# A change to a kernel

A Trainium2 kernel in raw Bass. Each change is traced through the code before it is run; then its result is given, and at the end why.

## The inputs

From the reference program:

~~~python
kernel_name = 'mk_seq_postln_d2_jaxref_r8_73c77d'
~~~

The reference program's inputs, by name, type and shape:

~~~text
L0_attn_x: float32 [16, 256, 128]
L0_attn_w_qkv: float32 [128, 384]
L0_attn_w_out: float32 [128, 128]
L0_ffn_gate_w: float32 [128, 8]
L0_ffn_gate_b: float32 [8]
L0_ffn_w1: float32 [8, 128, 256]
L0_ffn_b1: float32 [8, 256]
L0_ffn_w2: float32 [8, 256, 128]
L0_ffn_b2: float32 [8, 128]
L1_attn_w_in: float32 [384, 128]
L1_attn_b_in: float32 [384]
L1_attn_w_out: float32 [128, 128]
L1_attn_b_out: float32 [128]
L1_ffn_gate_w: float32 [15, 128]
L1_ffn_fc1_w: float32 [15, 256, 128]
L1_ffn_fc1_b: float32 [15, 256]
L1_ffn_geglu_mult: float32 [15, 128]
L1_ffn_fc2_w: float32 [15, 128, 128]
L1_ffn_fc2_b: float32 [15, 128]
L1_ffn_s_fc1_w: float32 [512, 128]
L1_ffn_s_fc1_b: float32 [512]
L1_ffn_s_geglu_mult: float32 [256]
L1_ffn_s_fc2_w: float32 [128, 256]
L1_ffn_s_fc2_b: float32 [128]
~~~

## The kernel

This version passes the check below. Parts that the changes do not touch are left out, as marked.

~~~python
from contextlib import ExitStack
import concourse.bass as bass
from concourse import mybir
F32 = mybir.dt.float32
BF16 = mybir.dt.bfloat16
U32 = mybir.dt.uint32
I32 = mybir.dt.int32
ALU = mybir.AluOpType
ACT = mybir.ActivationFunctionType
AX = mybir.AxisListType
NB = 16
T = 256
D = 128
NH = 16
HD = D // NH
NA = 2 * NB
SCALE = float(HD) ** -0.5
E0, E1 = 8, 15
EXPERTS = (E0, E1)
TOPK = (2, 3)
# ... lines 21 to 30 left out
NQK = 4
DMA = 16
# ... lines 33 to 52 stand in the diff
    return 1 if q >= 2 * NB - 2 else 2 * (q % 2)
def group_of(q):
    for g, (L, b0, n) in enumerate(GROUP):
        if q // NB == L and b0 <= q % NB < b0 + n:
            return g
def page_group(n):
    g = 0
    while g + 1 < len(GROUP) and n >= FIRST_PAGE[g + 1]:
        g += 1
    return g
def page_chunk(n):
# ... lines 64 to 69 stand in the diff
C1_FROM = len([1 for g, _, _ in CHUNK if g < len(GROUPS[0])])
def w_slot(n):
    m = n - F1_FROM
# ... lines 73 to 76 left out
def y_slot(c):
    return c % RY, c // RY
WCOLS = (5 * D + 2, 4 * D + 2)
W_B = (4 * D, 2 * D)
W_2 = (2 * D, 2 * D + 2)
W_B2 = (4 * D + 2, 3 * D + 2)
# ... lines 83 to 93 stand in the diff
C_GW = C_BV + 1
NCOLS = C_GW + E0 + E1
# ... lines 96 to 98 left out
RW, RX, RT, RH, RG, RY, RC = 4, 3, 3, 3, 2, 4, 2
RW1, RX1 = 7, 8
TAB_PIECES = [(e, min(e + 2, E1)) for e in range(0, E1, 2)]
X_PIECES = ((0, 2), (2, 4), (4, 8), (8, 16))
# ... lines 103 to 116 left out
def shared_y_bank(b):
    return ("N", "T1")[b % 2]
PRM = {"l_stack": 6.92, "l_max": (8.35, 7.31), "l_x": (1.9, 4.76), "l_w": (8.38, 3.27), "l_y": (4.27, 2.1),
       "period": (43.36, 60.53, 36.87), "first": (27.05, 14.59, 83.66, 49.95), "lag_s": (0.85, 16.54, 46.08, 152.24),
       "step_s": (0.0, 0.43, 9.36, 2.4), "lag_t": (39.76, 135.78, 276.09, 59.46), "step_t": (4.32, 3.24, 5.81, 3.56),
# ... lines 122 to 129 stand in the diff
       "qk1": (272.0, 267.21, 209.85), "max1": (2.53, 66.98, 79.89), "wv1": (363.12, 174.54),
       "pj1": (294.2, 21.72, 136.16, 135.96), "rt1": (21.92, 10.13, 0.0, 4.68, 26.42, 0.0, 300.06),
       "shift": (-56.57, -51.66, -18.12, -8.61, -49.07, 8.03, 58.14, -60.0, -17.44, -37.71, -54.24, -22.61, -50.33, 10.91, 45.55, 2.64, -14.85, 24.97, -37.15, -25.9, -59.03, -23.31, -28.38, 20.52, -12.67, -60.0, -12.28, -29.66, 11.75, -60.0, -42.47, -19.0),
       "ld": (46.54, 197.42, 48.59, 72.66, 5.67), "clear": (43.37, 1.44), "comb": 47.6}
def plan():
    steps = {}
    def add(due, on, busy, tail, name, *x, after=(), bank=None, frees=None):
        steps[(name,) + x] = (due, on, busy * (PRM["pe"] if on == "PE" else 1.0), tail, after, bank, frees)
    P = PRM["period"]
    N0 = len(GROUPS[0])
    def norm(kind, q, t, after):
        last = kind == 1 and q >= NB
# ... lines 142 to 146 left out
    def attention(a, t):
        L, b = a // NB, a % NB
        ph = a // 8
        qk, mx, wv, pj, rt = [PRM[k + ("", "1")[L]] for k in ("qk", "max", "wv", "pj", "rt")]
# ... lines 151 to 200 left out
        add(t + rt[0], "PE", 0.42, 0.25, "logits", a, after=[("x_T2_keep", a), ("route_diff", a - 4), ("route_hot", a - 4)], bank="N")
        add(t + rt[1], "DVE", 0.9, 0.1, "route_top", a, after=[("logits", a)], frees="N")
        add(t + rt[2], "POOL", 0.42, 0.1, "route_diff", a, after=[("route_top", a), ("route_weight", a - 4)])
# ... lines 204 to 213 stand in the diff
        L = GROUP[g][0]
        pages = chunk_pages(c)
        rw, rx = ((RW, RX), (RW1, RX1))[L]
        C0 = (0, C1_FROM)[L]
# ... lines 218 to 224 stand in the diff
            add(t, "ACT", 0.4, 0.1, "page_T_keep", n, after=[("page_T", n), ("fc1", n - RT)], frees=x_bank(n))
            add(t + PRM["pg"][0], "PE", 0.87, 0.25, "fc1", n, after=[("page_T_keep", n), ("w_load", n), ("fc2", n - RH), ("activate", n - RG),
# ... lines 227 to 232 left out
            stored = [("page_store", c - RY)]
# ... lines 234 to 237 left out
    def shared(b, t):
        for u in range(2):
            add(t + u, "PE", 0.87, 0.25, "shared_fc1", b, u, after=[("x_T2_keep", NB + b), ("shared_act", b - 2, u), ("weigh_V", NA - 1, BURSTS - 1)], bank=shared_bank(b, u))
            add(t + u + 1.0, "ACT", 0.49, 0.1, "shared_gelu", b, u,
# ... lines 242 to 264 stand in the diff
        for i in range(n):
            q = q0 + i
            for blk in range(2):
# ... lines 268 to 274 stand in the diff
            if L:
                add(due_combine + gap * i + 11.0, "SP", 0.44, 2.2, "store_out", q, after=[("normalise", 1, q)])
# ... lines 277 to 284 left out
    for k, (lo, hi) in enumerate(TAB_PIECES):
# ... lines 286 to 290 left out
    routed = [attention(a, starts[a]) for a in range(NA)]
# ... lines 292 to 296 left out
    for g in range(N0, len(GROUP)):
        r = routed[NB + GROUP[g][1] + GROUP[g][2] - 1]
        step, i = PRM["f1_step"][g - N0], g - N0
# ... lines 300 to 308 left out
def lay_out(steps):
# ... lines 310 to 317 left out
    for key, (_, _, _, _, after, _, _) in steps.items():
        need = [k for k in set(after) if k in steps]
# ... lines 320 to 329 left out
    while len(order) < len(steps):
        best = None
        for on, queue in can_go.items():
# ... lines 333 to 337 left out
            if begins:
                first = min(begins.values())
                due, key = min((steps[k][0], k) for k, at in begins.items() if at <= first + PRM["wait"][ENGINES.index(on)])
# ... lines 341 to 343 left out
        at, key = best
        _, on, busy, tail, _, bank, frees = steps[key]
# ... lines 346 to 352 left out
        done = at + busy + tail
# ... lines 354 to 370 left out
        self.sem, self.per = sem, per
    def at(self, i, n):
        return i * self.per + n
    def all(self, i):
        return (i + 1) * self.per
def build(nc, x_in, xT_in, cols_in, rows_in, bmat_in, wqk_in, wvo_in, w0_in, w1_in, w2_in, b2_in, sw1_in, out):
    ctx = ExitStack()
    with ctx:
        def sb(name, shape, dt=F32):
            return ctx.enter_context(nc.sbuf_tensor(name, shape, dt))
        def dram(name, shape, dt=F32):
            return nc.dram_tensor(name, shape, dt, kind="Internal").ap()
        def signal(name, per=1):
            return Signal(ctx.enter_context(nc.semaphore(name)), per)
        X = sb("X", [D, 2 * NB, D])
        xG1 = sb("xG1", [D, NB, T])
        xG0 = sb("xG0", [D, 2, T])
        xT = sb("xT", [D, 2, T])
# ... lines 389 to 403 left out
        ix = sb("ix", [D, 4, 2, 8], U32)
        lg = [sb(f"lg{L}", [D, 4, 2, EXPERTS[L]]) for L in range(2)]
# ... lines 406 to 429 stand in the diff
        xpT = sb("xpT", [D, RT, T])
        hT = sb("hT", [D, RH, 2, T])
        gl = sb("gl", [D, RG, T])
        yb = [sb(f"yb{i}", [D, 2, 2, D]) for i in range(RY)]
        G = [sb(f"G{i}", [D, 2, 3, D]) for i in range(RC)]
        cols = sb("cols", [D, NCOLS])
        rows = sb("rows", [D, NROWS])
        bmat = sb("bmat", [D, 8 * D], BF16)
# ... lines 438 to 444 left out
        zeros = sb("zeros", [D, T])
# ... lines 446 to 450 left out
        def w_of(n):
            ring, i, _ = w_slot(n)
            return W[:, i, :] if ring == 0 else qk_words[:, i * WCOLS[1]:(i + 1) * WCOLS[1]]
        def x_of(c):
            ring, i, _ = x_slot(c)
# ... lines 456 to 463 left out
        xs = [dram(f"xs{i}", (XS_PAGES[i] * PAGE, D)) for i in range(2)]
        yd = [dram(f"yd{g}", (PAGES[g] * PAGE, D)) for g in range(NG)]
# ... lines 466 to 468 left out
        bank = {n: ctx.enter_context(nc.psum_tensor(f"bank_{n}", [D, 2 * T], F32)) for n in BANKS[4:]}
# ... lines 470 to 473 left out
        ones = bmat[:, D:2 * D]
# ... lines 475 to 479 left out
        fill_sem = signal("filled")
# ... lines 481 to 489 left out
        mult_in = signal("mult_in")
# ... lines 491 to 496 stand in the diff
        qk_ps = signal("qk_ps")
# ... lines 498 to 535 left out
        diffed = signal("diffed", 2)
# ... lines 537 to 551 stand in the diff
        pT_kept = signal("pT_kept")
# ... lines 553 to 568 left out
        def wait_x(eng, b):
            for i, (lo, hi) in enumerate(X_PIECES):
                if lo <= b < hi:
                    eng.wait_ge(x_loaded[i].sem, DMA)
        def wait_xT(eng, a):
            if a < NB:
# ... lines 575 to 587 stand in the diff
        block = ctx.enter_context(nc.Block())
        @block.sync
        def _(sp):
            def load_first():
                sp.dma_start(wqk[:, 0, :], wqk_in[0]).then_inc(early_in.sem, DMA)
            def load_consts():
                sp.dma_start(wvo[:, 0, :], wvo_in[0]).then_inc(const_in.sem, DMA)
                sp.dma_start(cols[:, :], cols_in).then_inc(const_in.sem, DMA)
                sp.dma_start(bmat[:, :], bmat_in).then_inc(const_in.sem, DMA)
            def load_xT(a):
# ... lines 598 to 600 left out
                sp.dma_start(xT[:, a % 2, :], xT_in[:, a, :]).then_inc(xT_loaded[a % 2].sem, DMA)
            def load_x(i):
                lo, hi = X_PIECES[i]
# ... lines 604 to 607 left out
            def load_later():
# ... lines 609 to 611 left out
                sp.dma_start(w2m, w2_in[:, 0:E1, :]).then_inc(mult_in.sem, DMA)
                sp.dma_start(w2s[:, :, :], w2_in[:, E1:E1 + 2, :]).then_inc(mult_in.sem, DMA)
                sp.dma_start(b2[:, 0, :], b2_in[0:E1]).then_inc(mult_in.sem, DMA)
                sp.dma_start(b2[:, 1, :], b2_in[E1:E1 + 1].rearrange("o d -> (o d)").partition_broadcast(E1)).then_inc(mult_in.sem, DMA)
            def clear_xs(k):
                i, lo, hi = FILL_STEPS[k]
# ... lines 618 to 624 stand in the diff
                sp.dma_start(t[:, :, 0:W_2[1]], w1_in[lo:hi]).then_inc(tab_copied.sem, DMA)
                sp.wait_ge(mult_done.sem, 3)
                sp.dma_start(t[:, :, W_2[1]:W_2[1] + D].rearrange("e p c -> p e c"), w2m[:, lo:hi, :]).then_inc(tab_copied.sem, DMA)
                sp.dma_start(t[:, :, W_B2[1]:W_B2[1] + D], b2[lo:hi, 0:1, :].broadcast_to((hi - lo, D, D))).then_inc(tab_copied.sem, DMA)
# ... lines 629 to 633 left out
            def stack(a):
# ... lines 635 to 640 left out
                for lane in range(2):
                    run = parts_of[:, :, lane * NP * T:(lane + 1) * NP * T]
                    for row, n, src in ((0, 3, run.rearrange("i d c -> (i d) c").rearrange("(s r) c -> r s c", s=2)),
                                        (3, 2, run.rearrange("(m i) d c -> (i d) m c", m=3)[:, 0::2, :]),
                                        (5, 1, run.rearrange("i d c -> d i c")[:, 0::5, :])):
# ... lines 646 to 660 stand in the diff
                _, i, used = w_slot(n)
                if used:
                    sp.wait_ge(y_kept.sem, y_kept.all(n - (RW, RW1)[L]))
                elif L:
                    sp.wait_ge(st_ps.sem, st_ps.all(NA - 3))
                sp.dma_start(w_of(n)[:, 0:WCOLS[L]], (w0_in, wtab)[L][bass.ds(e, 1)].rearrange("o p c -> (o p) c"))\
                    .then_inc(w_loaded[L][i].sem, DMA)
            def x_load(c):
                g, j, n = CHUNK[c]
                if j == 0:
                    sp.wait_ge(scattered[g].sem, GROUP[g][2] * 2 * TOPK[GROUP[g][0]] * DMA)
                ring, i, used = x_slot(c)
                if used:
                    sp.wait_ge(pT_ps.sem, pT_ps.all(chunk_pages(c - (RX, RX1)[ring])[-1]))
                elif ring:
                    sp.wait_ge(y_kept.sem, y_kept.all(F1_FROM - 1))
                sp.dma_start(x_of(c)[:, 0:n, :, :], xs[g % 2][j * PAGE:(j + n) * PAGE].rearrange("(m p c) d -> p m c d", p=D, c=2))\
                    .then_inc(p_loaded[ring][i].sem, DMA)
            def page_store(c):
                g, j, n = CHUNK[c]
                sp.wait_ge(y_kept.sem, y_kept.all(chunk_pages(c)[-1]))
                sp.dma_start(yd[g][j * PAGE:(j + n) * PAGE].rearrange("(m p c) d -> p m c d", p=D, c=2), y_of(c)[:, 0:n, :, :])\
                    .then_inc(y_stored[y_slot(c)[0]].sem, DMA)
# ... lines 684 to 694 left out
        def _(pool):
            pool.memset(zeros[:, :], 0.0).then_inc(fill_sem.sem, 1)
# ... lines 697 to 714 left out
            def inverse_std(k, q):
# ... lines 716 to 728 left out
                pool.tensor_scalar(r[:, 2, :], mv[:, k, q, :, 0], -1.0, None, ALU.mult).then_inc(powered[k].sem, 1)
# ... lines 730 to 732 left out
                pool.tensor_tensor(r[:, 3, :], r[:, 2, :], r[:, 1, :], ALU.mult).then_inc(powered[k].sem, 1)
            def route_diff(a):
# ... lines 735 to 742 left out
                pool.tensor_tensor(dm[L][:, b % 4, :, n:n + k], m8[:, a % 4, :, 0:k], top.broadcast_to((D, 2, k)), ALU.subtract)\
                    .then_inc(diffed.sem, 1)
# ... lines 745 to 793 stand in the diff
                act.wait_ge(xT_ps.sem, xT_ps.all(a - NB))
                act.wait_ge(v_ps.sem, v_ps.all(a - 2))
                act.wait_ge(qk_ps.sem, qk_ps.all(a - 2))
                act.activation(xT[:, a % 2, :], bank["M"][:, 0:T], ACT.Copy).then_inc(xT_kept.sem, 1)
# ... lines 798 to 832 left out
            def exp(a, p):
                act.wait_ge(st_ps.sem, st_ps.at(a, p + 1))
                if NH * a + 2 * p >= PSLOTS:
                    _, before, u = before_pair(a, p)
                    act.wait_ge(o_ps.sem, o_ps.at(before, u + 1))
# ... lines 838 to 850 left out
                act.activation(OnT[:, :], bank["N"][:, 0:T], ACT.Copy).then_inc(onT_kept.sem, 1)
# ... lines 852 to 858 left out
                act.activation(o, bank["N"][:, 0:T], ACT.Copy).then_inc(gT_kept.sem, 1)
# ... lines 860 to 863 left out
            def normalise(k, q):
# ... lines 865 to 908 left out
        def _(pe):
            held = {}
# ... lines 911 to 977 left out
            def scores_T(a, p):
# ... lines 979 to 989 left out
                held["T0"] = held["T1"] = exped.sem, exped.at(a, p + 1)
            def weigh_V(a, u):
# ... lines 992 to 1007 left out
                held["O"] = o_kept.sem, o_kept.at(a, u + 1)
            def O_T(a):
# ... lines 1010 to 1015 left out
                held["N"] = o_norm.sem, o_norm.all(a)
            def O_back(a):
# ... lines 1018 to 1022 left out
                held["N"] = onT_kept.sem, onT_kept.all(a)
            def proj(a):
# ... lines 1025 to 1030 left out
                held["N"] = summed.sem, summed.all(a)
            def x_T2(a):
# ... lines 1033 to 1037 left out
                held["N"] = gT_kept.sem, gT_kept.all(a)
            def logits(a):
# ... lines 1040 to 1048 left out
                held["N"] = lg_kept.sem, lg_kept.all(a)
            def ranks(a):
# ... lines 1051 to 1054 left out
                one = mk[L][:, a % 4, :, :]
                pe.matmul(N[:, 0:n], upper, one[:, 0, :], start=True, stop=True, skip_group_check=True)
                pe.matmul(N[:, n:2 * n], upper, one[:, 1, :], start=True, stop=False, skip_group_check=True)
                pe.matmul(N[:, n:2 * n], ones, one[:, 0, :], start=False, stop=True, skip_group_check=True)
# ... lines 1059 to 1065 stand in the diff
                ring, k, used = x_slot(c)
                pe.wait_ge(p_loaded[ring][k].sem, p_loaded[ring][k].all(used))
                for blk in range(2):
                    m = pe.transpose(B[:, blk * D:(blk + 1) * D], x_of(c)[:, i, blk, :], ident)
                m.then_inc(pT_ps.sem, 1)
                held[x_bank(n)] = pT_kept.sem, pT_kept.all(n)
            def fc1(n):
# ... lines 1073 to 1080 left out
                held[k] = acted.sem, acted.all(n)
            def fc2(n):
# ... lines 1083 to 1093 left out
                held[k] = y_kept.sem, y_kept.all(n)
            def shared_fc1(b, u):
# ... lines 1096 to 1101 left out
                held[k] = sh_acted.sem, sh_acted.at(b, u + 1)
            def shared_fc2(b):
# ... lines 1104 to 1113 left out
                held[k] = sh_added.sem, sh_added.all(b)
            def bias_rows():
# ... lines 1116 to 1119 left out
                held["N"] = bv_ready.sem, 3
# ... lines 1121 to 1125 left out
        def _(dve):
# ... lines 1127 to 1129 left out
                dve.tensor_tensor(t, bank["N"][:, 0:D], t, ALU.add).then_inc(bv_ready.sem, 1)
            def prepare():
# ... lines 1132 to 1134 left out
                dve.tensor_copy(bvb[:, :], cols[:, C_BV:C_BV + 1].broadcast_to((D, D))).then_inc(bv_ready.sem, 1)
# ... lines 1136 to 1164 left out
            def max_neg(a):
                neg, mid, low = [mp[:, a % 2, 0:2, :, i, :] for i in range(3)]
                dve.wait_ge(maxed.sem, maxed.all(a))
                if a < NB:
                    last = mp[:, a % 2, 1, :, 0, :]
# ... lines 1170 to 1192 left out
                dve.tensor_tensor(t, bank["N"][:, 0:T].rearrange("p (c d) -> p c d", c=2), t, ALU.add)\
                    .then_inc(summed.sem, 1)
            def stats(k, q):
# ... lines 1196 to 1203 left out
                for blk in range(2):
                    dve.bn_stats(st6[:, k, q % 4, blk, :], X[:, 2 * (q % NB) + blk, :]).then_inc(statted[k].sem, 1)
# ... lines 1206 to 1211 left out
            def normalise(k, q):
# ... lines 1213 to 1240 left out
            def route_hot(a):
# ... lines 1242 to 1251 left out
                with nc.allow_low_precision(reason="zeros and ones"):
                    dve.tensor_reduce(mk[L][:, a % 4, :, :], o.rearrange("p c k e -> p c e k"), AX.X, ALU.add)\
                        .then_inc(hot.sem, 1)
# ... lines 1255 to 1273 stand in the diff
                sig = weighted[L]
                e, s, w = dm[L][:, b % 4, :, :], gs[L][:, b, :, :], wk[L][:, b, :, :]
                dve.wait_ge(gexped.sem, gexped.all(a))
                dve.tensor_reduce(s[:, :, 0:1], e[:, :, 0:n].unsqueeze(2), AX.X, ALU.add).then_inc(sig.sem, 1)
                if L == 1:
                    dve.tensor_reduce(s[:, :, 1:2], e[:, :, n:n + k].unsqueeze(2), AX.X, ALU.add).then_inc(sig.sem, 1)
                    dve.wait_ge(sig.sem, sig.at(b, 2))
                    dve.scalar_tensor_tensor(out=s[:, :, 0], in0=s[:, :, 0], scalar=1e-20, in1=s[:, :, 1],
                                             op0=ALU.mult, op1=ALU.add).then_inc(sig.sem, 1)
                dve.wait_ge(sig.sem, sig.at(b, (1, 3)[L]))
                dve.reciprocal(s[:, :, 1], s[:, :, 0]).then_inc(sig.sem, 1)
                dve.wait_ge(sig.sem, sig.at(b, (2, 4)[L]))
                dve.tensor_tensor(w, e[:, :, n:n + k], s[:, :, 1:2].broadcast_to((D, 2, k)), ALU.mult).then_inc(sig.sem, 1)
# ... lines 1287 to 1329 stand in the diff
                m = n - F1_FROM
                dve.wait_ge(gelued.sem, gelued.all(m))
                if n >= RH:
                    dve.wait_ge(y_ps.sem, y_ps.all(n - RH))
                dve.scalar_tensor_tensor(out=hT[:, n % RH, 0, :], in0=bank[h_bank(n)][:, 0:T],
                                         scalar=w_of(n)[:, W_B[1]:W_B[1] + 1], in1=gl[:, m % RG, :],
                                         op0=ALU.add, op1=ALU.mult).then_inc(acted.sem, 1)
            def page_keep(n):
# ... lines 1338 to 1346 left out
            def combine(q, blk):
                L, b = q // NB, q % NB
                sig = combined[L]
                i = b % RC
                dve.wait_ge(gathered[L][i][blk].sem, gathered[L][i][blk].all(b // RC))
# ... lines 1352 to 1357 left out
                for k in range(TOPK[L]):
                    if k:
                        dve.wait_ge(sig.sem, sig.at(b, TOPK[L] * blk + k))
                    dve.scalar_tensor_tensor(out=t, in0=G[i][:, blk, k, :], scalar=wk[L][:, b, blk, k:k + 1], in1=t,
                                             op0=ALU.mult, op1=ALU.add).then_inc(sig.sem, 1)
            def shared_act(b, u):
# ... lines 1364 to 1366 left out
                dve.scalar_tensor_tensor(out=P[:, 2 * (b % 2) + 1, u * T:(u + 1) * T], in0=bank[shared_bank(b, u)][:, 0:T],
                                         scalar=cols[:, C_SB + 2 * u:C_SB + 2 * u + 1], in1=P[:, 2 * (b % 2), u * T:(u + 1) * T],
                                         op0=ALU.add, op1=ALU.mult).then_inc(sh_acted.sem, 1)
            def shared_add(b):
                g = group_of(NB + b)
                dve.wait_ge(shy_ps.sem, shy_ps.all(b))
                dve.wait_ge(scattered[g].sem, GROUP[g][2] * 2 * TOPK[1] * DMA)
                t = X[:, 2 * b:2 * b + 2, :]
                dve.tensor_tensor(t, bank[shared_y_bank(b)][:, 0:T].rearrange("p (c d) -> p c d", c=2), t, ALU.add)\
                    .then_inc(sh_added.sem, 1)
# ... lines 1377 to 1383 stand in the diff
    import numpy as np
    import concourse.bacc as bacc
# ... lines 1386 to 1389 left out
    part = np.arange(D)
# ... lines 1391 to 1406 left out
    mult = np.concatenate([a["L1_ffn_geglu_mult"], a["L1_ffn_s_geglu_mult"].reshape(2, D)], axis=0)
    sw1 = a["L1_ffn_s_fc1_w"].reshape(2, 2, D, D).transpose(3, 1, 0, 2).reshape(D, 2, 2 * D)
    sb1 = a["L1_ffn_s_fc1_b"].reshape(2, 2, D).transpose(2, 1, 0).reshape(D, 4)
# ... lines 1410 to 1430 stand in the diff
        "xT_in": a["L0_attn_x"].transpose(2, 0, 1),
        "cols_in": cols,
# ... lines 1433 to 1450 left out
~~~

## The check

Each version is built for the chip and then run in the instruction-level simulator with its race detector on. The run must end, and the outputs must be finite and agree with the reference within bounds. A version can fail by a data race, a semaphore race, a deadlock, NaN or inf, wrong values, a read of memory that it has not written, or a refusal by the build. The simulator fills memory that was never written with NaN and refuses most reads of bytes that still belong to an earlier tile. The race detector takes semaphore waits and drains, with what follows from them, as order. Queue order serves between TensorE's matmuls and transposes, except in the row-tile case below; on another engine it does not order a compute instruction's write after an earlier compute instruction's read, whatever the distance. It also counts as data races, when nothing orders them, two engines on one PSUM bank and 32-partition quadrant, reads included; two matmuls from different row tiles of one tiling mode into one bank and quadrant; and two Pool instructions in which different Q7 cores both read or both write the same 16 partitions, the cores being counted from each operand's start partition. A wait on an engine's compute instruction covers its earlier compute instructions. Most reads of SBUF or PSUM bytes last written under another tensor's name are refused, padding included.

## Change 1, to the kernel above

~~~diff
--- before.py
+++ after.py
@@ -33,20 +33,29 @@
 PAGE = 256
 SLOTS = 6
 TWO_ONES = 1.0019378662109375
-GROUPS = ((8, 8), (10, 6))
+GROUPS = ((8, 8), (16,))
 GROUP = []
 for L_ in range(2):
     b0_ = 0
     for n_ in GROUPS[L_]:
         GROUP.append((L_, b0_, n_))
         b0_ += n_
-PAGES = [TOPK[L] * n * T // PAGE + EXPERTS[L] - 1 for L, _, n in GROUP]
+def pages_begun(L, n):
+    return TOPK[L] * n * T // PAGE + EXPERTS[L] - 1
+PAGES = [pages_begun(L, n) for L, _, n in GROUP]
 FIRST_PAGE = [sum(PAGES[:g]) for g in range(len(GROUP))]
 NPAGES = sum(PAGES)
 F1_FROM = sum(PAGES[:len(GROUPS[0])])
 CHUNK = [(g, j, min(2, PAGES[g] - j)) for g in range(len(GROUP)) for j in range(0, PAGES[g], 2)]
+TABLES = []
+for g_, (L_, _, n_) in enumerate(GROUP):
+    if n_ > 12:
+        TABLES += [(g_, 12, 0, TOPK[L_] * 12 * T // PAGE), (g_, n_, TOPK[L_] * 12 * T // PAGE, PAGES[g_])]
+    else:
+        TABLES.append((g_, n_, 0, PAGES[g_]))
 XS_PAGES = [max(PAGES[g] for g in range(len(GROUP)) if g % 2 == i) for i in range(2)]
 FILL = 4
+FIRST_FILLS = 3
 FILL_STEPS = [(i, j, min(j + FILL, hi)) for half in range(2) for i in range(2)
               for lo, hi in [((0, PAGES[i]), (PAGES[i], XS_PAGES[i]))[half]] for j in range(lo, hi, FILL)]
 def power_batches(q):
@@ -64,6 +73,14 @@
     g = page_group(n)
     j = n - FIRST_PAGE[g]
     return CHUNK.index((g, j - j % 2, min(2, PAGES[g] - j + j % 2))), j % 2
+def table_of(n):
+    g = page_group(n)
+    return [i for i, (k, _, lo, hi) in enumerate(TABLES) if k == g and lo <= n - FIRST_PAGE[g] < hi][0]
+def chunks_for(q):
+    g = group_of(q)
+    L, b0, _ = GROUP[g]
+    n = min(PAGES[g], pages_begun(L, q % NB - b0 + 1))
+    return [c for c, (k, j, _) in enumerate(CHUNK) if k == g and j < n]
 def chunk_pages(c):
     g, j, n = CHUNK[c]
     return [FIRST_PAGE[g] + j + i for i in range(n)]
@@ -83,11 +100,9 @@
 C_ID = 0
 C_IOTA = C_ID + D
 C_J = C_IOTA + E1
-C_BASE = C_J + 1
-C_TRI = C_BASE + E1
-C_THR = C_TRI + E1 * E1
-THR_N = max(n for _, _, n in GROUP)
-C_BQK = C_THR + THR_N
+C_LAST = C_J + 1
+C_END = C_LAST + E1
+C_BQK = C_END + E1
 C_SB = C_BQK + 2
 C_MULT = C_SB + 4
 C_BV = C_MULT + E1 + 2
@@ -122,8 +137,8 @@
        "lag_o": (2.31, 2.04, 23.56, 14.66), "v": (69.7, 126.76, 289.25, 323.14),
        "lag_r": (55.47, 110.53, 84.51, 28.46), "pre": (47.3, 5.19), "pre_w": (42.7, 134.99), "gap": 263.82,
        "f0": (11.07, 10.62), "f0_step": (0.0, 13.81), "f0_g": (92.82, 43.08), "f0_gap": (312.85, 156.6),
-       "f1": 235.82, "f1_step": (0.45, 62.19), "f1_g": (400.0, 224.45), "f1_gap": (326.74, 87.98),
-       "sh": (306.27, 69.1), "sh_step": (219.15, 47.9), "scat": (310.56, 51.07), "xT": 28.43,
+       "f1": 100.0, "f1_step": (2.0,), "f1_g": (10.0,), "f1_gap": (12.0,),
+       "sh": (60.0,), "sh_step": (5.0,), "scat": (3.0, 2.5, 3.0, 2.0), "xT": 28.43,
        "norm": (41.57, 273.93), "qk": (42.17, 55.72, 83.21), "max": (199.26, 72.17, 36.66), "wv": (396.51, 85.85),
        "pj": (130.8, 0.01, 12.14, 199.43), "rt": (61.66, 211.61, 127.07, 1.3, 12.72, 66.46, 224.97),
        "pg": (159.62, 307.95, 55.53, 19.09), "wait": (0.12, 0.16, 0.0, 0.0, 0.36), "pe": 1.11,
@@ -204,10 +219,18 @@
         add(t + 2.8, "ACT", 0.24, 0.1, "route_exp", a, after=[("route_diff", a)])
         add(t + rt[3], "DVE", (0.44, 0.56)[L], 0.1, "route_hot", a, after=[("route_top", a), ("ranks", a - 4)])
         add(t + rt[4], "PE", 0.2, 0.25, "ranks", a, after=[("route_hot", a), ("route_pos_mul", a - 4)], bank="N")
-        add(t + rt[5], "DVE", 0.3, 0.1, "route_rank", a, after=[("ranks", a), ("route_rank", a - 1)], frees="N")
+        add(t + rt[5], "DVE", (1.35, 1.45)[L], 0.1, "route_rank", a, after=[("ranks", a), ("route_rank", a - 1)], frees="N")
         add(t + 3.6, "POOL", 0.28, 0.1, "route_pos_mul", a, after=[("route_rank", a), ("route_pos", a - 4)])
         add(t + rt[6], "DVE", (0.6, 0.88)[L], 0.1, "route_weight", a, after=[("route_exp", a)])
         add(t + 4.2, "DVE", 0.26, 0.1, "route_pos", a, after=[("route_pos_mul", a)])
+        g = group_of(a)
+        i = b - GROUP[g][1]
+        need = PAGES[g] if g else (FIRST_FILLS * FILL if pages_begun(L, i + 1) <= FIRST_FILLS * FILL else PAGES[g])
+        filled = [k for k, (j, lo, _) in enumerate(FILL_STEPS) if j == g % 2 and lo < need]
+        read = [("page_T", FIRST_PAGE[g - 1] - 1)] if g >= 2 else []
+        for j in range(2 * TOPK[L]):
+            add(t + PRM["scat"][2 * L] + PRM["scat"][2 * L + 1] * j, "POOL", 1.26, 2.5, "scatter", a, j // TOPK[L], j % TOPK[L],
+                after=[("route_pos", a), ("normalise", 0, a), ("clear_xs", filled[-1])] + read)
         return t + 4.0
     def chunk(c, t, step):
         g, j, m = CHUNK[c]
@@ -218,7 +241,7 @@
         add(t - PRM["pre"][L], "SP", 0.48, PRM["l_x"][L], "x_load", c, after=[("scatter", q, 1, TOPK[q // NB] - 1) for q in range(2 * NB) if group_of(q) == g]
             + [("page_T", n) for n in chunk_pages(c - rx)[-1:] if c >= C0 + rx] + ([("page_keep", F1_FROM - 1)] if L else []))
         for i, n in enumerate(pages):
-            add(t - PRM["pre_w"][L] + step * i, "SP", 1.12, PRM["l_w"][L], "w_load", n, after=[("table_row", g), ("page_keep", n - rw) if not L or n >= F1_FROM + rw else ()]
+            add(t - PRM["pre_w"][L] + step * i, "SP", 1.12, PRM["l_w"][L], "w_load", n, after=[("table_row", table_of(n)), ("page_keep", n - rw) if not L or n >= F1_FROM + rw else ()]
                 + ([("build_w1", len(TAB_PIECES) - 1), ("scores_T", NA - 3, NP - 1)] if L else []))
         for n in pages:
             add(t, "PE", 0.23, 0.25, "page_T", n, after=[("x_load", c), ("fc1", n - RT), ("row_max", NA - 1, NP - 1) if x_bank(n) == "S1" else ()], bank=x_bank(n))
@@ -242,23 +265,18 @@
                 after=[("shared_fc1", b, u), ("shared_act", b - 2, u), ("weigh_V", NA - 1, BURSTS - 1)])
             add(t + u + 1.5, "DVE", 0.5, 0.1, "shared_act", b, u, after=[("shared_gelu", b, u), ("shared_fc2", b - 2)],
                 frees=shared_bank(b, u))
-        add(t + 3.2, "PE", 0.87, 0.25, "shared_fc2", b, after=[("shared_act", b, 0), ("shared_act", b, 1)], bank=shared_y_bank(b))
+        add(t + 3.2, "PE", 0.87, 0.25, "shared_fc2", b, after=[("shared_act", b, 0), ("shared_act", b, 1), ("ranks", NA - 1)], bank=shared_y_bank(b))
         add(t + 4.2, "DVE", 0.44, 0.1, "shared_add", b,
             after=[("shared_fc2", b)] + [("scatter", q, 1, TOPK[q // NB] - 1) for q in range(2 * NB) if group_of(q) == group_of(NB + b)],
             frees=shared_y_bank(b))
     def group(g, t, due_pages, step, due_combine, gap):
         L, b0, n = GROUP[g]
         q0 = L * NB + b0
-        add(t, "DVE", 2.2, 0.1, "table", g, after=[("route_rank", q0 + n - 1)])
-        add(t + 2.5, "SP", 0.48, 2.4, "table_row", g, after=[("table", g)])
-        for i in range(n):
-            add(t + 2.5 + i, "POOL", 0.37, 0.1, "ypos_mul", q0 + i, after=[("table", g), ("ypos_add", q0 + i - 2)])
-            add(t + 3 + i, "DVE", 0.5, 0.1, "ypos_add", q0 + i, after=[("ypos_mul", q0 + i), ("route_pos", q0 + i)])
-            filled = [k for k, (j, lo, _) in enumerate(FILL_STEPS) if j == g % 2 and lo < PAGES[g]]
-            read = [("page_T", FIRST_PAGE[g - 1] - 1)] if g >= 2 else []
-            for j in range(2 * TOPK[L]):
-                add(t + PRM["scat"][0] + PRM["scat"][1] * (TOPK[L] * i + j / 2), "POOL", 1.26, 2.5, "scatter", q0 + i, j // TOPK[L], j % TOPK[L],
-                    after=[("ypos_add", q0 + i), ("normalise", 0, q0 + i), ("clear_xs", filled[-1])] + read)
+        for i, (k, nb, _, _) in enumerate(TABLES):
+            if k == g:
+                at = t if nb == n else routed[q0 + nb - 1]
+                add(at, "DVE", 1.1, 0.1, "table", i, after=[("route_rank", q0 + nb - 1)])
+                add(at + 2.5, "SP", 0.48, 2.4, "table_row", i, after=[("table", i)])
         first = [c for c, (k, _, _) in enumerate(CHUNK) if k == g]
         for i, c in enumerate(first):
             chunk(c, due_pages + 2 * step * i, step)
@@ -268,7 +286,7 @@
                 t = due_combine + gap * (i + blk / 2)
                 for k in range(TOPK[L]):
                     add(t + gap * k / (2 * TOPK[L]), "POOL", 1.26, 2.4, "gather", q, blk, k,
-                        after=[("page_store", c) for c in first] + [("ypos_add", q), ("combine", q - RC, blk)])
+                        after=[("page_store", c) for c in chunks_for(q)] + [("route_pos", q), ("combine", q - RC, blk)])
                 add(t + PRM["comb"], "DVE", (0.6, 0.88)[L], 0.1, "combine", q, blk,
                     after=[("gather", q, blk, TOPK[L] - 1), ("route_weight", q)] + ([("shared_add", q - NB)] if L else []))
             norm(1, q, due_combine + gap * (i + 0.5) + PRM["comb"] + 1.5, [("combine", q, 0), ("combine", q, 1)])
@@ -406,24 +424,19 @@
         dm = [sb(f"dm{L}", [D, 4, 2, EXPERTS[L] + TOPK[L]]) for L in range(2)]
         eq = [sb(f"eq{L}", [D, NB, 2, TOPK[L], EXPERTS[L]], BF16) for L in range(2)]
         eqr = [sb(f"eqr{L}", [D, 4, 2, TOPK[L], EXPERTS[L]]) for L in range(2)]
-        eqs = [sb(f"eqs{L}", [D, 2, 2, TOPK[L], EXPERTS[L]]) for L in range(2)]
         mk = [sb(f"mk{L}", [D, 4, 2, EXPERTS[L]], BF16) for L in range(2)]
-        rk = [sb(f"rk{L}", [D, 4, 2, EXPERTS[L]]) for L in range(2)]
-        count = [sb(f"count{L}", [D, NB, EXPERTS[L]]) for L in range(2)]
+        rk = [sb(f"rk{L}", [D, 4, 3, EXPERTS[L]]) for L in range(2)]
+        over = sb("over", [D, 2, 3, E1])
+        begun = sb("begun", [D, 2, E1])
+        jump = sb("jump", [D, 2, E1])
+        ends = [sb(f"ends{L}", [D, NB, EXPERTS[L]]) for L in range(2)]
         gs = [sb(f"gs{L}", [D, NB, 2, 2]) for L in range(2)]
         wk = [sb(f"wk{L}", [D, NB, 2, TOPK[L]]) for L in range(2)]
-        pos = [sb(f"pos{L}", [D, 2 * NB, TOPK[L]]) for L in range(2)]
         ypos = [sb(f"ypos{L}", [D, 2 * NB, TOPK[L]], U32) for L in range(2)]
-        move = [sb(f"move{L}", [D, 2 * NB, TOPK[L]]) for L in range(2)]
         NG = len(GROUP)
-        nbk = sb("nbk", [D, NG, E1])
-        thr = sb("thr", [D, E1, THR_N])
-        cbt = sb("cbt", [D, E1, E1])
-        cb = sb("cb", [D, NG, E1])
-        gte = sb("gte", [D, NG, E1])
-        ej = sb("ej", [D, NG, 1])
-        shift = sb("shift", [D, NG, 2, E1])
-        tabi = sb("tabi", [D, NG], I32)
+        owner = sb("owner", [D, NB * E1])
+        ej = sb("ej", [D, len(TABLES)])
+        tabi = sb("tabi", [D, len(TABLES)], I32)
         tabrow = sb("tabrow", [1, NG, max(PAGES)], I32)
         W = sb("W", [D, RW, WCOLS[0]])
         xp = [sb(f"xp{i}", [D, 2, 2, D]) for i in range(RX)]
@@ -491,6 +504,7 @@
         mult_done = signal("mult_done")
         tab_copied = signal("tab_copied", 3 * DMA)
         xs_clear = [signal(f"xs_clear{g}") for g in range(len(GROUP))]
+        xs_clear_first = signal("xs_clear_first")
         xT_ps = signal("xT_ps")
         xT_kept = signal("xT_kept")
         bias_added = signal("bias_added")
@@ -537,15 +551,13 @@
         gexped = signal("gexped")
         hot = signal("hot", 2)
         rank_ps = signal("rank_ps")
-        ranked = signal("ranked", 2)
+        ranked = signal("ranked", 8)
         posmul = signal("posmul")
         weighted = [signal("weighted0", 3), signal("weighted1", 5)]
         placed = signal("placed")
-        shifted = signal("shifted")
-        yplaced = signal("yplaced", 2)
         scattered = [signal(f"scattered{g}") for g in range(NG)]
-        tabled = signal("tabled", 9)
-        tab_moved = [signal(f"tab_moved{g}") for g in range(NG)]
+        tabled = signal("tabled", 3)
+        tab_moved = [signal(f"tab_moved{i}") for i in range(len(TABLES))]
         w_loaded = [[signal(f"w_loaded{L}{i}", DMA) for i in range((RW, RW1)[L])] for L in range(2)]
         p_loaded = [[signal(f"p_loaded{L}{i}", DMA) for i in range((RX, RX1)[L])] for L in range(2)]
         pT_ps = signal("pT_ps")
@@ -575,13 +587,20 @@
                 eng.wait_ge(xT_loaded[a % 2].sem, xT_loaded[a % 2].all(a // 2))
             else:
                 eng.wait_ge(xT_kept.sem, xT_kept.all(a - NB))
-        def wait_stored(eng, g):
-            done = [y_slot(c)[0] for c, (k, _, _) in enumerate(CHUNK) if k <= g]
+        def wait_stored(eng, q):
+            last = chunks_for(q)[-1]
+            done = [y_slot(c)[0] for c in range(last + 1)]
             for i, stored in enumerate(y_stored):
-                eng.wait_ge(stored.sem, done.count(i) * DMA)
+                if i in done:
+                    eng.wait_ge(stored.sem, done.count(i) * DMA)
         def xs_filled(g):
             lo, hi = (0, PAGES[g]) if g < 2 else (PAGES[g - 2], PAGES[g])
-            return len([1 for i, a, _ in FILL_STEPS if i == g % 2 and lo <= a < hi])
+            return len([1 for k, (i, a, _) in enumerate(FILL_STEPS) if i == g % 2 and lo <= a < hi and fill_signal(k) is xs_clear[g]])
+        def fill_signal(k):
+            i, lo, _ = FILL_STEPS[k]
+            if i == 0 and lo < FIRST_FILLS * FILL:
+                return xs_clear_first
+            return xs_clear[i if lo < PAGES[i] else i + 2]
         CONST_LOADS = 3
         LATE_LOADS = 3
         FILLS = 3 + 3 * 2
@@ -618,7 +637,7 @@
                 if k == 0:
                     sp.wait_ge(fill_sem.sem, 1)
                 dst = xs[i][lo * PAGE:hi * PAGE].rearrange("(p m) d -> p (m d)", p=D).rearrange("p (m c) -> p m c", c=T)
-                sp.dma_start(dst, zeros[:, :].unsqueeze(1).broadcast_to((D, hi - lo, T))).then_inc(xs_clear[i if lo < PAGES[i] else i + 2].sem, DMA)
+                sp.dma_start(dst, zeros[:, :].unsqueeze(1).broadcast_to((D, hi - lo, T))).then_inc(fill_signal(k).sem, DMA)
             def build_w1(k):
                 lo, hi = TAB_PIECES[k]
                 t = wtab[lo:hi]
@@ -646,15 +665,16 @@
                         at = lane * HALF + row * HD
                         sp.dma_start(QK[at:at + n * HD, a % NQK, :, :, :].rearrange("r s h t -> r s (h t)"), src)\
                             .then_inc(stacked[a % NQK].sem, DMA)
-            def table_row(g):
-                sp.wait_ge(tabled.sem, tabled.all(g))
-                sp.dma_start(tabrow[:, g, 0:PAGES[g]], tabi[0:PAGES[g], g:g + 1]).then_inc(tab_moved[g].sem, DMA)
+            def table_row(i):
+                g, _, lo, hi = TABLES[i]
+                sp.wait_ge(tabled.sem, tabled.all(i))
+                sp.dma_start(tabrow[:, g, lo:hi], tabi[lo:hi, i:i + 1]).then_inc(tab_moved[i].sem, DMA)
             def w_load(n):
                 g = page_group(n)
                 L = GROUP[g][0]
                 j = n - FIRST_PAGE[g]
-                if j == 0:
-                    sp.wait_ge(tab_moved[g].sem, DMA)
+                if j == TABLES[table_of(n)][2]:
+                    sp.wait_ge(tab_moved[table_of(n)].sem, DMA)
                 if n == F1_FROM:
                     sp.wait_ge(tab_copied.sem, tab_copied.all(len(TAB_PIECES) - 1))
                 e = sp.value_load(tabrow[0:1, g, j:j + 1], min_val=0, max_val=EXPERTS[L] - 1)
@@ -745,49 +765,42 @@
             def route_pos_mul(a):
                 L = a // NB
                 n, k = EXPERTS[L], TOPK[L]
-                pool.wait_ge(ranked.sem, ranked.at(a, 1))
+                pool.wait_ge(ranked.sem, ranked.at(a, 7))
                 if a >= 4:
                     pool.wait_ge(placed.sem, placed.all(a - 4))
                 pool.tensor_tensor(eqr[L][:, a % 4, :, :, :], eq[L][:, a % NB, :, :, :],
-                                   rk[L][:, a % 4, :, :].unsqueeze(2).broadcast_to((D, 2, k, n)), ALU.mult)\
+                                   rk[L][:, a % 4, 0:2, :].unsqueeze(2).broadcast_to((D, 2, k, n)), ALU.mult)\
                     .then_inc(posmul.sem, 1)
-            def ypos_mul(q):
-                L, b = q // NB, q % NB
-                n, k = EXPERTS[L], TOPK[L]
-                g = group_of(q)
-                pool.wait_ge(tabled.sem, tabled.at(g, 6))
-                if q >= 2:
-                    pool.wait_ge(yplaced.sem, yplaced.at(q - 2, 1))
-                pool.tensor_tensor(eqs[L][:, q % 2, :, :, :], eq[L][:, b, :, :, :],
-                                   shift[:, g, 1, 0:n].unsqueeze(1).unsqueeze(1).broadcast_to((D, 2, k, n)), ALU.mult)\
-                    .then_inc(shifted.sem, 1)
             def scatter(a, blk, k):
                 L, b = a // NB, a % NB
                 g = group_of(a)
-                if b == GROUP[g][1] and blk == 0 and k == 0:
-                    pool.wait_ge(xs_clear[g].sem, xs_filled(g) * DMA)
-                    if g >= 2:
-                        pool.wait_ge(pT_ps.sem, pT_ps.all(FIRST_PAGE[g - 1] - 1))
-                pool.wait_ge(yplaced.sem, yplaced.all(a))
+                if b == GROUP[g][1] and blk == 0 and k == 0 and g >= 2:
+                    pool.wait_ge(pT_ps.sem, pT_ps.all(FIRST_PAGE[g - 1] - 1))
+                if g % 2 == 0:
+                    pool.wait_ge(xs_clear_first.sem, FIRST_FILLS * DMA)
+                if g or pages_begun(L, b - GROUP[g][1] + 1) > FIRST_FILLS * FILL:
+                    for h in range(g % 2, g + 1, 2):
+                        pool.wait_ge(xs_clear[h].sem, xs_filled(h) * DMA)
+                pool.wait_ge(placed.sem, placed.all(a))
                 pool.wait_ge(normed[0].sem, normed[0].all(a))
                 pool.indirect_dma_start(xs[g % 2], bass.IndirectOffsetOnAxis(ypos[L][:, 2 * b + blk, k:k + 1], 0),
                                         X[:, 2 * b + blk, :], None).then_inc(scattered[g].sem, DMA)
             def gather(q, blk, k):
                 L, b = q // NB, q % NB
                 g = group_of(q)
-                if b == GROUP[g][1] and blk == 0 and k == 0:
-                    wait_stored(pool, g)
+                if blk == 0 and k == 0:
+                    wait_stored(pool, q)
                 i, u = b % RC, b // RC
                 if b >= RC:
                     pool.wait_ge(combined[L].sem, combined[L].at(b - RC, TOPK[L] * (blk + 1)))
                 elif L == 1:
                     pool.wait_ge(combined[0].sem, combined[0].at(NB - RC + b, TOPK[0] * (blk + 1)))
-                pool.wait_ge(yplaced.sem, yplaced.all(q))
+                pool.wait_ge(placed.sem, placed.all(q))
                 pool.indirect_dma_start(G[i][:, blk, k, :], None, yd[g],
                                         bass.IndirectOffsetOnAxis(ypos[L][:, 2 * b + blk, k:k + 1], 0))\
                     .then_inc(gathered[L][i][blk].sem, DMA)
             run_plan({"residual_bias": residual_bias, "inverse_std": inverse_std,
-                      "route_diff": route_diff, "route_pos_mul": route_pos_mul, "ypos_mul": ypos_mul, "scatter": scatter, "gather": gather})
+                      "route_diff": route_diff, "route_pos_mul": route_pos_mul, "scatter": scatter, "gather": gather})
         @block.scalar
         def _(act):
             def x_T_keep(a):
@@ -1059,7 +1072,7 @@
                 pe.matmul(N[:, 2 * n:3 * n], ones, one[:, 0, :], start=True, stop=False, skip_group_check=True)
                 pe.matmul(N[:, 2 * n:3 * n], ones, one[:, 1, :], start=False, stop=True, skip_group_check=True)\
                     .then_inc(rank_ps.sem, 1)
-                held["N"] = ranked.sem, ranked.all(a)
+                held["N"] = ranked.sem, ranked.at(a, 1)
             def page_T(n):
                 B = free(x_bank(n))
                 c, i = page_chunk(n)
@@ -1255,19 +1268,33 @@
             def route_rank(a):
                 L, b = a // NB, a % NB
                 n = EXPERTS[L]
-                g = group_of(a)
-                N = bank["N"]
+                t, m, u, j = rk[L][:, a % 4, :, :], over[:, 0, :, 0:n], over[:, 1, :, 0:n], jump[:, 0, 0:n]
                 dve.wait_ge(rank_ps.sem, rank_ps.all(a))
-                if b == GROUP[g][1]:
-                    before = cols[:, C_BASE:C_BASE + n]
+                if b == GROUP[group_of(a)][1]:
+                    last, end, total = cols[:, C_LAST:C_LAST + n], cols[:, C_END:C_END + n], 0.0
                 else:
-                    before = count[L][:, b - 1, :]
+                    last, end, total = rk[L][:, (a - 1) % 4, 2, :], ends[L][:, b - 1, :], begun[:, (a - 1) % 2, n - 1:n]
                     dve.wait_ge(ranked.sem, ranked.all(a - 1))
                 if a >= 4:
                     dve.wait_ge(posmul.sem, posmul.all(a - 4))
-                dve.tensor_tensor(rk[L][:, a % 4, :, :], N[:, 0:2 * n].rearrange("p (c e) -> p c e", c=2),
-                                  before.unsqueeze(1).broadcast_to((D, 2, n)), ALU.add).then_inc(ranked.sem, 1)
-                dve.tensor_tensor(count[L][:, b, :], N[:, 2 * n:3 * n], before, ALU.add).then_inc(ranked.sem, 1)
+                dve.tensor_tensor(t, bank["N"][:, 0:3 * n].rearrange("p (c e) -> p c e", c=3),
+                                  last.unsqueeze(1).broadcast_to((D, 3, n)), ALU.add).then_inc(ranked.sem, 1)
+                dve.wait_ge(ranked.sem, ranked.at(a, 1))
+                dve.tensor_tensor(m, t, end.unsqueeze(1).broadcast_to((D, 3, n)), ALU.is_ge).then_inc(ranked.sem, 1)
+                dve.wait_ge(ranked.sem, ranked.at(a, 2))
+                dve.tensor_tensor_scan(begun[:, a % 2, 0:n], m[:, 2, :], zeros[:, 0:n], total, ALU.add, ALU.add)\
+                    .then_inc(ranked.sem, 1)
+                dve.wait_ge(ranked.sem, ranked.at(a, 3))
+                dve.scalar_tensor_tensor(out=j, in0=begun[:, a % 2, 0:n], scalar=float(PAGE), in1=end,
+                                         op0=ALU.mult, op1=ALU.subtract).then_inc(ranked.sem, 1)
+                dve.wait_ge(ranked.sem, ranked.at(a, 4))
+                dve.scalar_tensor_tensor(out=u, in0=j.unsqueeze(1).broadcast_to((D, 3, n)), scalar=float(-PAGE), in1=m,
+                                         op0=ALU.add, op1=ALU.mult).then_inc(ranked.sem, 1)
+                dve.tensor_tensor(jump[:, 1, 0:n], j, m[:, 2, :], ALU.mult).then_inc(ranked.sem, 1)
+                dve.wait_ge(ranked.sem, ranked.at(a, 5))
+                dve.tensor_tensor(t, t, u, ALU.add).then_inc(ranked.sem, 1)
+                dve.wait_ge(ranked.sem, ranked.at(a, 6))
+                dve.tensor_tensor(ends[L][:, b, :], end, jump[:, 1, 0:n], ALU.add).then_inc(ranked.sem, 1)
             def route_weight(a):
                 L, b = a // NB, a % NB
                 n, k = EXPERTS[L], TOPK[L]
@@ -1287,43 +1314,21 @@
             def route_pos(a):
                 L, b = a // NB, a % NB
                 dve.wait_ge(posmul.sem, posmul.all(a))
-                dve.tensor_reduce(pos[L][:, 2 * b:2 * b + 2, :], eqr[L][:, a % 4, :, :, :], AX.X, ALU.add)\
+                dve.tensor_reduce(ypos[L][:, 2 * b:2 * b + 2, :], eqr[L][:, a % 4, :, :, :], AX.X, ALU.add)\
                     .then_inc(placed.sem, 1)
-            def ypos_add(q):
-                L, b = q // NB, q % NB
-                o = move[L][:, 2 * b:2 * b + 2, :]
-                dve.wait_ge(shifted.sem, shifted.all(q))
-                dve.tensor_reduce(o, eqs[L][:, q % 2, :, :, :], AX.X, ALU.add).then_inc(yplaced.sem, 1)
-                dve.wait_ge(yplaced.sem, yplaced.at(q, 1))
-                dve.wait_ge(placed.sem, placed.all(q))
-                dve.tensor_tensor(ypos[L][:, 2 * b:2 * b + 2, :], o, pos[L][:, 2 * b:2 * b + 2, :], ALU.add)\
-                    .then_inc(yplaced.sem, 1)
-            def table(g):
-                L, b0, nb = GROUP[g]
+            def table(i):
+                g, nb, _, _ = TABLES[i]
+                L, b0, _ = GROUP[g]
                 n = EXPERTS[L]
-                sig = tabled
-                c = count[L][:, b0 + nb - 1, :]
+                o = owner[:, 0:nb * n]
                 dve.wait_ge(ranked.sem, ranked.all(L * NB + b0 + nb - 1))
-                dve.tensor_tensor(thr[:, 0:n, 0:nb], c.unsqueeze(2).broadcast_to((D, n, nb)),
-                                  cols[:, C_THR:C_THR + nb].unsqueeze(1).broadcast_to((D, n, nb)), ALU.is_gt)\
-                    .then_inc(sig.sem, 1)
-                dve.wait_ge(sig.sem, sig.at(g, 1))
-                dve.tensor_reduce(nbk[:, g, 0:n], thr[:, 0:n, 0:nb], AX.X, ALU.add).then_inc(sig.sem, 1)
-                dve.wait_ge(sig.sem, sig.at(g, 2))
-                tri = cols[:, C_TRI:C_TRI + E1 * E1].rearrange("p (a b) -> p a b", a=E1)
-                dve.tensor_tensor(cbt[:, 0:n, 0:n], tri[:, 0:n, 0:n], nbk[:, g, 0:n].unsqueeze(1).broadcast_to((D, n, n)),
-                                  ALU.mult).then_inc(sig.sem, 1)
-                dve.wait_ge(sig.sem, sig.at(g, 3))
-                dve.tensor_reduce(cb[:, g, 0:n], cbt[:, 0:n, 0:n], AX.X, ALU.add).then_inc(sig.sem, 1)
-                dve.wait_ge(sig.sem, sig.at(g, 4))
-                dve.tensor_tensor(shift[:, g, 0, 0:n], cb[:, g, 0:n], nbk[:, g, 0:n], ALU.subtract).then_inc(sig.sem, 1)
-                dve.wait_ge(sig.sem, sig.at(g, 5))
-                dve.tensor_scalar(shift[:, g, 1, 0:n], shift[:, g, 0, 0:n], float(PAGE), None, ALU.mult).then_inc(sig.sem, 1)
-                dve.tensor_scalar(gte[:, g, 0:n], cb[:, g, 0:n], cols[:, C_J:C_J + 1], None, ALU.is_le).then_inc(sig.sem, 1)
-                dve.wait_ge(sig.sem, sig.at(g, 7))
-                dve.tensor_reduce(ej[:, g, :], gte[:, g:g + 1, 0:n], AX.X, ALU.add).then_inc(sig.sem, 1)
-                dve.wait_ge(sig.sem, sig.at(g, 8))
-                dve.tensor_scalar(tabi[:, g:g + 1], ej[:, g, :], float(n - 1), None, ALU.min).then_inc(sig.sem, 1)
+                dve.scalar_tensor_tensor(out=o.rearrange("p (b e) -> p b e", e=n), in0=ends[L][:, b0:b0 + nb, :],
+                                         scalar=cols[:, C_J:C_J + 1], in1=cols[:, C_IOTA:C_IOTA + n].unsqueeze(1).broadcast_to((D, nb, n)),
+                                         op0=ALU.is_equal, op1=ALU.mult).then_inc(tabled.sem, 1)
+                dve.wait_ge(tabled.sem, tabled.at(i, 1))
+                dve.tensor_reduce(ej[:, i:i + 1], o, AX.X, ALU.max).then_inc(tabled.sem, 1)
+                dve.wait_ge(tabled.sem, tabled.at(i, 2))
+                dve.tensor_scalar(tabi[:, i:i + 1], ej[:, i:i + 1], float(n - 1), None, ALU.min).then_inc(tabled.sem, 1)
             def activate(n):
                 if n < F1_FROM:
                     return
@@ -1377,7 +1382,7 @@
             dve.memset(bank["O"][:, :], 0.0).then_inc(cleared_O.sem, 1)
             run_plan({"qk_rest": qk_rest, "qk_low": qk_low, "prepare": prepare, "bias_add": bias_add, "row_max": row_max, "max_neg": max_neg,
                       "O_norm": O_norm, "sum": add_up, "stats": stats, "normalise": normalise, "route_top": route_top, "route_hot": route_hot,
-                      "route_rank": route_rank, "route_weight": route_weight, "route_pos": route_pos, "ypos_add": ypos_add, "table": table,
+                      "route_rank": route_rank, "route_weight": route_weight, "route_pos": route_pos, "table": table,
                       "activate": activate, "page_keep": page_keep, "combine": combine, "shared_act": shared_act,
                       "shared_add": shared_add})
 def kernel(**inputs):
@@ -1410,21 +1415,20 @@
     cols = np.zeros((D, NCOLS), f32)
     cols[:, C_ID:C_ID + D] = np.eye(D)
     cols[:, C_IOTA:C_IOTA + E1] = np.arange(E1)
-    cols[:, C_J] = part
-    cols[:, C_TRI:C_TRI + E1 * E1] = np.tril(np.ones((E1, E1), f32)).reshape(-1)
-    cols[:, C_THR:C_THR + THR_N] = PAGE * np.arange(THR_N)
+    cols[:, C_J] = PAGE * (part + 1)
+    cols[:, C_LAST:C_LAST + E1] = -1
     cols[:, C_BV] = b_in[2 * D:]
     cols[:, C_BQK:C_BQK + 2] = np.stack([b_in[0:D][perm], b_in[D:2 * D][perm]], axis=1)
     cols[:, C_SB:C_SB + 4] = sb1
     cols[:, C_MULT:C_MULT + E1 + 2] = mult.transpose(1, 0)
     cols[:, C_GW:C_GW + E0 + E1] = np.concatenate([a["L0_ffn_gate_w"], a["L1_ffn_gate_w"].transpose(1, 0)], axis=1)
-    after = part[None, :] > part[:, None]
+    upto = part[None, :] >= part[:, None]
     row = part % HALF
     first = np.eye(D, dtype=f32)[row]
     second = np.eye(D, dtype=f32)[HALF + row]
     future = [part[None, :] > row[:, None], part[None, 0:HALF] > row[:, None],
               row[:, None] > part[None, 0:HALF], HALF + row[:, None] > part[None, :]]
-    bmat = np.concatenate([after.astype(f32), np.ones((D, D), f32), np.eye(D, dtype=f32), first, second]
+    bmat = np.concatenate([upto.astype(f32), np.ones((D, D), f32), np.eye(D, dtype=f32), first, second]
                           + [np.where(m, f32(NEG), f32(0)) for m in future], axis=1).astype(ml_dtypes.bfloat16)
     arrays = {
         "x_in": a["L0_attn_x"],
~~~

### Trace

1. The hunks, in order.
- `GROUPS` becomes ((8,8),(16,)); `TABLES`, `FIRST_FILLS`, `table_of` and `chunks_for` are new.
- The `cols` map becomes `C_J`, `C_LAST`, `C_END`.
- Plan times and edges: scatters move into `attention`, `w_load` follows `table_row` by table, `gather` follows `chunks_for(q)`, and `shared_fc2` follows `ranks`.
- SBUF: `rk` has 3 rows; `over`, `begun`, `jump`, `ends`, `owner` are new; `pos`, `move`, `count` and `thr` are among those gone.
- Semaphores: `xs_clear_first` is new; `ranked` has 8 per sample, `tabled` 3 per table; `shifted` and `yplaced` go.
- SP, Pool, PE and DVE bodies change for fills, tables, scatter, gather, N release, rank, position and table.
- Host: `upto` is inclusive, and `C_J` holds page ends.

2. Sizes. PAGES = 2*8+7 = 23, 23, then 3*16+14 = 62. F1_FROM = 46 and NPAGES = 108. CHUNK has 12+12+31 = 55 entries. TABLES = (0,8,0,23), (1,8,0,23), (2,12,0,36), (2,16,36,62). The 62 pages fit in 128 partitions of `tabi`. The f1 and sh tuples hold one entry, for the single layer-1 group. `owner` adds 960 bytes, while `thr`, `cbt` and others go, so space does not grow much.

3. Does the online rank compute right positions? First sample: `last` = -1, `end` = 0, `total` = 0. The inclusive triangle gives a token's rank plus 1, so `t` is the zero-based rank. Column c=2 is count-1. `m` is 1 where t >= end, so a used expert begins a page. The scan counts pages over experts. `j` = begun*256 - end, `u` = (j-256)*m, so t becomes (begun-1)*256 + (t-end). `ends` moves to begun*256 where m[2] is 1. One sample gives an expert at most 256 tokens and last <= end-1, so one new page always suffices. A middle sample takes its total from `begun[:, (a-1)%2, n-1:n]`. At a=8 and a=16 the columns reset `last` and `end`, and 0.0 resets the total. The matrix entry [k,m] is m >= k, which gives the inclusive sum. The values agree.

4. The `ranked` counts: t 1, m 2, scan 3, j 4, u 5, jump1 6, t 7, ends 8. That is eight, matching the signal. `u` and jump1 follow at(a,4), t follows 5, and ends follows 6. At a=8 no wait on all(7) is written. Can the write of `over` cross sample 7's reads? The wait at(8,1) = 65 needs all 64 earlier increments, so `over`, `begun` and `jump` are free after it. The first write is rk[0], whose sample-4 value was read by Pool (posmul wait) and by sample 5's first add, and DVE has since waited on all(6) in sample 7. No race there.

5. PE frees N at `ranked.at(a, 1)`. Only the first add reads bank N; later ops read SBUF. That instruction has one PSUM input. The release is sufficient.

6. `zeros` is a new DVE read in the scan, with no `fill_sem` wait beside it. Who orders it? Pool's memset is its first instruction. `inverse_std` on Pool increments `powered` later, and normalisation of X needs it before logits, route_top, route_hot and ranks. DVE waits `rank_ps`, which follows that chain. A wait on a Pool compute instruction covers its earlier compute instructions. Some links are in left-out lines, but the data chain cannot work without them.

7. Fills. FILL_STEPS: six for xs0 (0..23), six for xs1, ten for xs0 (23..62). The first three use `xs_clear_first`; `xs_filled` gives 3, 6, 10. Samples 0 and 1 begin at most 9 and 11 pages, under 12. Sample 2 can reach 13 and waits `xs_clear[0]` for 48. Group 2 waits h = 0 and 2, plus the first. The destination AP names all of xs0 while other fills may run; the passing version likewise left its second-half xs0 fills unordered with group 0's scatters under the same AP, so the check goes by real rows. Rows stay below the bound: the sum of ceilings is at most 2n+7 pages.

8. Scatter of group 2 starts with a=16 into xs0. It waits pT_ps.all(22), the last page of group 0, so those loads are over. Its source X waits `normed`, and its offsets wait `placed.all(a)`. `x_load` at j==0 waits 16*2*3*16 = 1536 on scattered[2], the whole count.

9. Gather reads `yd[g]` before all stores. For q=0, n = 9 pages, so chunks j = 0..8 and last = 4; slots 0,1,2,3,0 give waits 32,16,16,16. For q=31, n = 62 and the wait covers every chunk. Positions of sample i lie below pages_begun(i+1). Later page stores touch other rows. The wait stands only at (blk 0, k 0): can (q,1,0) issue first? It has a later due and needs combine(q-RC,1), which follows combine(q-RC,0) by the `combined` counts, so it does not. A slot's next store is issued after the earlier one was waited for, through page_keep, so counts cannot mix.

10. Combine writes X after scatter has read it: the gather waits a stored chunk, which follows x_load of the group, which waited all scatters. The chain still holds without the group-wide store wait.

11. Table. `ends[b,e] == 256*(p+1)` times e, maximum over samples and experts. Every begun page ends in some row of `ends`, and unused pages give 0. After 12 samples at least 36*256/256 = 36 pages are begun, so table 2's rows are final. `owner` is reused after at(i-1,2). The counts need tables in index order; due times follow routed samples 7, 15, 27, 31. `w_load` waits `tab_moved` at j = 0 and j = 36. The tabrow ranges are disjoint.

12. `route_pos` now reduces fp32 straight into U32 `ypos`. The values are whole numbers below 15872, exact under the fp32 arithmetic that the Trainium skill gives for VectorE. Would the builder refuse add into U32 outside `allow_low_precision`? The bf16 reduce into `mk` uses that guard. Nothing printed shows that a 4-byte integer output needs it; this stays a risk. The scan with an fp32 [D,1] initial is an ordinary operand form.

13. No certain fault appears. The riskiest new access is the early gather from `yd`, closed by `wait_stored(pool, q)` over `chunks_for(q)`. The remaining doubt is the U32 reduce at build, then plan order. The forecast is a pass.

Verdict before the run: it passes the check (chance of passing: 73 in 100).

### Result

The version was refused by the build.

~~~text
ValueError: Not accumulating in float32! This might be a precision bug. Fix or silence `with nc.allow_low_precision(reason=...):`
  line 1138, in build: @block.vector
  line 1383, in _: run_plan({"qk_rest": qk_rest, "qk_low": qk_low, "prepare": prepare, "bias_add": bias_add, "row_max": row_max, "max_neg": max_neg,
  line 386, in run_plan: ops[name](*x)
  line 1317, in route_pos: dve.tensor_reduce(ypos[L][:, 2 * b:2 * b + 2, :], eqr[L][:, a % 4, :, :, :], AX.X, ALU.add)\
~~~

## Trying a fix

Step 12 named this risk. The message's line 1317 is `route_pos`, whose `ALU.add` reduce writes U32 `ypos`. The sum needs an fp32 output, then a separate conversion before `placed` completes. The other changed reduce, into fp32 `ej`, takes a maximum and needs no such repair.

~~~diff
--- before.py
+++ after.py
@@ -433,4 +433,5 @@
         gs = [sb(f"gs{L}", [D, NB, 2, 2]) for L in range(2)]
         wk = [sb(f"wk{L}", [D, NB, 2, TOPK[L]]) for L in range(2)]
+        pos = [sb(f"pos{L}", [D, 2 * NB, TOPK[L]]) for L in range(2)]
         ypos = [sb(f"ypos{L}", [D, 2 * NB, TOPK[L]], U32) for L in range(2)]
         NG = len(GROUP)
@@ -555,5 +556,5 @@
         posmul = signal("posmul")
         weighted = [signal("weighted0", 3), signal("weighted1", 5)]
-        placed = signal("placed")
+        placed = signal("placed", 2)
         scattered = [signal(f"scattered{g}") for g in range(NG)]
         tabled = signal("tabled", 3)
@@ -1315,6 +1316,8 @@
                 L, b = a // NB, a % NB
                 dve.wait_ge(posmul.sem, posmul.all(a))
-                dve.tensor_reduce(ypos[L][:, 2 * b:2 * b + 2, :], eqr[L][:, a % 4, :, :, :], AX.X, ALU.add)\
+                dve.tensor_reduce(pos[L][:, 2 * b:2 * b + 2, :], eqr[L][:, a % 4, :, :, :], AX.X, ALU.add)\
                     .then_inc(placed.sem, 1)
+                dve.wait_ge(placed.sem, placed.at(a, 1))
+                dve.tensor_copy(ypos[L][:, 2 * b:2 * b + 2, :], pos[L][:, 2 * b:2 * b + 2, :]).then_inc(placed.sem, 1)
             def table(i):
                 g, nb, _, _ = TABLES[i]
~~~

The reduce now accumulates into fp32, and a waited copy converts whole numbers to U32. The printed waits use `placed.all`, so they scale to two increments per sample. Restoring `pos` costs 640 bytes per partition, less than the change freed. A left-out literal count on `placed` would break this, but is unlikely. The larger risk is a fault the build refusal hid, such as the early gathers racing with later page stores in one `yd` tensor. Chance of passing: 76 in 100.

The patched version passed the check.

The run confirms that a float32 sum into `pos`, then a waited copy into U32 `ypos`, satisfies the builder; the two increments of `placed` and the unbounded `yd[g]` gathers pass too. It was not run on a chip. The patch cures the fault for the check with every edge it needs. It gives up part of the saving, restoring `pos` and adding a copy. The plan's 0.26 for `route_pos` still leaves that copy out.

## Why change 1 failed

The builder refuses a `tensor_reduce` add whose output is not float32 unless the call is silenced; that rule comes from the message itself. Before the change, `pos[L]` took the sum in float32, and `ypos_add` converted it by an elementwise `tensor_tensor` add, which was accepted. The change removed both. Each sum has at most one non-zero term, a whole number below 62 * 256 = 15872, so its value was never in doubt.

On a chip. The build refuses this version, so no program exists and nothing reaches a chip.

The trace in hindsight. Step 12 stopped at the right line and kept it as a risk, but step 13 still forecast a pass. Its ground was "Nothing printed shows that a 4-byte integer output needs it", which leaves out how the printed reduces differ. Every other printed `tensor_reduce` with `ALU.add` writes float32, except the one into BF16 `mk`, which stands under `nc.allow_low_precision`. U32 is not float32, and the new call has no guard.

Step 7 inferred that the detector "goes by real rows", and step 9 relied on the same idea for the gathers, whose operand names all of `yd[g]` while later page stores may still run. The patched version keeps those operands whole and passes, so they are not a fault for this check; the run does not show by which rule the detector accepts them.

Step 9 ordered `gather(q, 1, 0)` after `gather(q, 0, 0)` through `combine(q-RC, ...)`. For q = 0 and 1 no such step exists. For later q, the order of the two combines only lets the first gather become ready no later than the second; no edge holds the second gather behind the first. For every q what gives that order is `lay_out`, which takes the gathers in sorted key order.

To carry over. When a change redirects an add reduction from a float32 tensor to one of another dtype, such as an integer or bf16 one, check that the call stands under `nc.allow_low_precision` or that the sum still goes through a float32 tensor; the element's width and the exactness of its values do not satisfy the builder.
